# Bidirectional selective-scan mixer, routed expert layers, and time and channel mixing

A Trainium2 kernel in raw Bass, and a series of changes to it. Each change is traced through the code, then its result is given.

The kernel gives each engine its own instruction stream in one block and orders the streams with named semaphores whose counts follow groups, quarters or scan steps. A bidirectional scan phase runs `UNITS` units of `STEPS` steps, then `pe_experts`, `act_experts`, `dve_experts` and `pool_experts` run an expert layer for `f == 0`. A time-mixing phase and a feed-forward phase over `GROUPS` = 8 groups follow, and the expert layer runs again for `f == 1`. Matmul results pass through eight banks of `PS`, which every phase reuses, while `k2` and `sg` alternate between two halves. Token rows leave through indirect DMAs from `rows_out` into `dispatched[f]`, and expert results are added back into `x`.

## The inputs

The reference program's inputs, by name, type and shape:

~~~text
L0_attn_a_x: float32 [16, 256, 128]
L0_attn_a_fwd_in_proj_w: float32 [512, 128]
L0_attn_a_fwd_conv_w: float32 [256, 4]
L0_attn_a_fwd_conv_b: float32 [256]
L0_attn_a_fwd_x_proj_w: float32 [40, 256]
L0_attn_a_fwd_dt_proj_w: float32 [256, 8]
L0_attn_a_fwd_dt_proj_b: float32 [256]
L0_attn_a_fwd_A_log: float32 [256, 16]
L0_attn_a_fwd_D: float32 [256]
L0_attn_a_fwd_out_proj_w: float32 [128, 256]
L0_attn_a_bwd_in_proj_w: float32 [512, 128]
L0_attn_a_bwd_conv_w: float32 [256, 4]
L0_attn_a_bwd_conv_b: float32 [256]
L0_attn_a_bwd_x_proj_w: float32 [40, 256]
L0_attn_a_bwd_dt_proj_w: float32 [256, 8]
L0_attn_a_bwd_dt_proj_b: float32 [256]
L0_attn_a_bwd_A_log: float32 [256, 16]
L0_attn_a_bwd_D: float32 [256]
L0_attn_a_bwd_out_proj_w: float32 [128, 256]
L0_attn_a_ln_gamma: float32 [128]
L0_attn_a_ln_beta: float32 [128]
L0_attn_b_ln1_g: float32 [128]
L0_attn_b_ln1_b: float32 [128]
L0_attn_b_ln2_g: float32 [128]
L0_attn_b_ln2_b: float32 [128]
L0_attn_b_att_time_mix: float32 [1, 1, 128]
L0_attn_b_att_combined_mix: float32 [1, 1, 128]
L0_attn_b_time_decay: float32 [128]
L0_attn_b_time_first: float32 [128]
L0_attn_b_Wk: float32 [128, 128]
L0_attn_b_Wv: float32 [128, 128]
L0_attn_b_Wr: float32 [128, 128]
L0_attn_b_Wo: float32 [128, 128]
L0_attn_b_ffn_time_mix: float32 [1, 1, 128]
L0_attn_b_ffn_combined_mix: float32 [1, 1, 128]
L0_attn_b_Fk: float32 [512, 128]
L0_attn_b_Fv: float32 [128, 512]
L0_attn_b_Fr: float32 [128, 128]
L0_ffn_gate_weight: float32 [8, 128]
L0_ffn_ln_gamma: float32 [128]
L0_ffn_ln_beta: float32 [128]
L0_ffn_wi: float32 [8, 128, 512]
L0_ffn_wo: float32 [8, 512, 128]
L0_ffn_conf_w1: float32 [64, 128]
L0_ffn_conf_b1: float32 [64]
L0_ffn_conf_w2: float32 [1, 64]
L0_ffn_conf_b2: float32 [1]
L0_ffn_comp_w: float32 [1, 128]
L0_ffn_comp_b: float32 [1]
~~~

## The kernel

This version passes the check below. Parts that the changes do not touch are left out, as marked.

~~~python
from contextlib import ExitStack
import concourse.bass as bass
from concourse import mybir
F32 = mybir.dt.float32
BF16 = mybir.dt.bfloat16
I32 = mybir.dt.int32
ALU = mybir.AluOpType
ACT = mybir.ActivationFunctionType
AX = mybir.AxisListType
P = 128
BATCH, T, D = 16, 256, 128
NTOK = BATCH * T
TILES = NTOK // P
GROUPS = 8
TG = TILES // GROUPS
QUARTERS = 4
TQ = TILES // QUARTERS
PAD = 3
TP = T + 2 * PAD
INNER, STATE, TAPS, RANK = 256, 16, 4, 8
HALVES = INNER // P
CB = 4
CT = CB * T
CHUNKS = BATCH // CB
STEPS = HALVES * STATE
LAG = 3
BC = 3 * 2 * STATE
UNITS = 2 * CHUNKS
SCHEDULE = [(("dt", 1, 0), [0]), (("dt", 1, 1), [1]), (("back", 0, 0), [2]), (("back", 0, 1), [3]),
# ... lines 30 to 34 left out
SILU_STEP = 22
def bank_tasks(u):
    def has(task):
        if task[:2] == ("dt", 1):
            return 0 <= u < UNITS
        return 0 < u if task[0] in ("back", "out") else u + 1 < UNITS
    return [(task, steps) for task, steps in SCHEDULE if has(task)]
def bank_count(u):
    return sum(len(bank_tasks(v)) for v in range(-1, u))
EXPERTS, CAP, FF = 8, 256, 512
FT = FF // P
SLOTS = EXPERTS * CAP
STILES = SLOTS // P
SE = CAP // P
ROW = D + 2
CLAMP = 60.0
EPS = 1e-5
COLS = ["conv_b_f0", "conv_b_f1", "conv_b_b0", "conv_b_b1", "dt_b_f0", "dt_b_f1", "dt_b_b0", "dt_b_b1",
        "D_f0", "D_f1", "D_b0", "D_b1", "ffn_g", "ffn_b", "ln1_g", "ln1_b", "ln2_g", "ln2_b",
        "att_tm", "att_cm", "ffn_tm", "ffn_cm", "decay", "first", "lo_mask", "hi_mask"]
COL = {n: i for i, n in enumerate(COLS)}
def layer(nc, x_in, cols_in, alog_in, rows_in, conv_in, inproj_in, xproj_in, dtproj_in, outproj_in, wsq_in,
          fk_in, fv_in, gate_in, wi_in, wo_in, ident_in, sel_in, tri_in, route_in, out):
    dispatched = [nc.dram_tensor(f"dispatched{f}", (SLOTS + NTOK, ROW), F32, kind="Internal").ap() for f in range(2)]
    combined = [nc.dram_tensor(f"combined{f}", (SLOTS + NTOK, D), F32, kind="Internal").ap() for f in range(2)]
    with ExitStack() as ctx:
        def sb(name, shape, dt=F32):
            return ctx.enter_context(nc.sbuf_tensor(name, shape, dt))
        sems = {}
        def sem(name):
            if name not in sems:
                sems[name] = ctx.enter_context(nc.semaphore(name))
            return sems[name]
# ... lines 68 to 91 left out
        PS = ctx.enter_context(nc.psum_tensor("PS", [P, 8, 512], F32))
        def col(name):
            return cols[:, COL[name]:COL[name] + 1]
        def tiles_of(q):
            return slice(TQ * q, TQ * q + TQ)
        inproj = w_misc[:, 0:1024].rearrange("p (r n) -> p r n", r=2)
# ... lines 98 to 101 left out
        def two(k):
            return work[:, 4 * k * CT:4 * (k + 1) * CT].rearrange("p (c h t) -> p c h t", c=2, h=HALVES)
# ... lines 104 to 116 left out
        X = [PS[:, 0:2, :], PS[:, 2:4, :]]
        CB1 = PS[:, 4, :]
        G = PS[:, 5, :]
        Y = PS[:, 6:8, :]
        yo = tokn
        def flat(ap):
            return ap.rearrange("p a n -> p (a n)")
# ... lines 124 to 146 left out
        SETUP = 15
        block = ctx.enter_context(nc.Block())
        def logit_bank(q):
            return PS[:, 2 + q % 2, 0:TQ * EXPERTS].rearrange("p (t e) -> p t e", e=EXPERTS)
        def count_bank(q):
            return PS[:, 4 + q % 2, 0:TQ * EXPERTS].rearrange("p (t e) -> p t e", e=EXPERTS)
        def sp_experts(sp, f):
# ... lines 154 to 161 left out
            for q in range(QUARTERS):
                sp.dma_start(got[:, tiles_of(q), :], src[:, tiles_of(q), :]).then_inc(sem(f"e{f}_got{q}"), 16)
        def act_experts(act, f):
            for i in range(QUARTERS + 2):
                if f == 0 and i < QUARTERS:
                    act.wait_ge(sem("n1_shift"), i + 1)
                    for j in range(TQ * i, TQ * i + TQ):
                        last = nc.scalar.activation(yo[:, j, :], yo[:, j, :], ACT.Identity,
                                                    scale=rstd[:, 0, j:j + 1], bias=shift[:, 0, j:j + 1])
                    last.then_inc(sem("n1_unit"), 1)
                if 0 <= i - 1 < QUARTERS:
                    for g in (2 * i - 2, 2 * i - 1):
                        act.wait_ge(sem(f"e{f}_turned"), g + 1)
                        if g >= 2:
                            act.wait_ge(sem(f"e{f}_logit"), g - 1)
                        nc.scalar.activation(tokT[:, g % 2, :], PS[:, g % 2, :], ACT.Identity, scale=col("ffn_g"),
                                             bias=col("ffn_b")).then_inc(sem(f"e{f}_tokT"), 1)
                if 0 <= i - 2:
                    act.wait_ge(sem(f"e{f}_sub"), i - 1)
                    if i >= 4:
                        act.wait_ge(sem(f"e{f}_den"), i - 3)
                    nc.scalar.activation(rt[2 + i % 2], rt[i % 2], ACT.Exp).then_inc(sem(f"e{f}_prob"), 1)
            for g in range(STILES // TG):
                act.wait_ge(sem(f"e{f}_din"), g + 1)
                nc.scalar.activation(dispT[:, 512 * g:512 * g + 512], PS[:, g % 2, :], ACT.Identity,
                                     scale=col("ffn_g"), bias=col("ffn_b")).then_inc(sem(f"e{f}_dT"), 1)
            for e in range(EXPERTS):
                act.wait_ge(sem(f"e{f}_h"), e + 1)
                if e >= 2:
                    act.wait_ge(sem(f"e{f}_o"), e - 1)
                b = 4 + 2 * (e % 2)
                nc.scalar.activation(hT[:, e % 2].rearrange("p i c -> p (i c)"), flat(PS[:, b:b + 2, :]),
                                     ACT.Gelu).then_inc(sem(f"e{f}_gelu"), 1)
        def pe_experts(pe, f):
            mm = nc.tensor.matmul
            def counts(q):
                pe.wait_ge(sem(f"e{f}_onehot"), q + 1)
                if q >= 2:
                    pe.wait_ge(sem(f"e{f}_index"), q - 1)
                earlier = count_bank(q)
                mm(earlier, tri[:, 0, :], onehot[:, tiles_of(q), :], start=True, stop=False)
                for j in range(TQ * q + TQ - 1):
                    to = slice(max(j + 1, TQ * q), TQ * q + TQ)
                    last = mm(earlier[:, to.start - TQ * q:, :], tri[:, 1, :],
                              onehot[:, j:j + 1, :].broadcast_to([P, to.stop - to.start, EXPERTS]), start=False,
                              stop=(j == TQ * q + TQ - 2))
                last.then_inc(sem(f"e{f}_counts"), 1)
            for q in range(QUARTERS + 1):
                if q < QUARTERS:
                    pe.wait_ge(sem(f"e{f}_out"), q + 1)
                    for g in (2 * q, 2 * q + 1):
                        if g >= 2:
                            pe.wait_ge(sem(f"e{f}_tokT"), g - 1)
                        for i in range(TG):
                            last = nc.tensor.transpose(PS[:, g % 2, D * i:D * i + D], tokn[:, TG * g + i, :],
                                                       ident[:])
                        last.then_inc(sem(f"e{f}_turned"), 1)
                    if q >= 2:
                        pe.wait_ge(sem(f"e{f}_sub"), q - 1)
                    for g in (2 * q, 2 * q + 1):
                        pe.wait_ge(sem(f"e{f}_tokT"), g + 1)
                        for i in range(TG):
                            last = mm(logit_bank(q)[:, TG * (g % 2) + i, :], tokT[:, g % 2, P * i:P * i + P], gateT[:], start=True,
                                      stop=True)
                        last.then_inc(sem(f"e{f}_logit"), 1)
                if q >= 1:
                    counts(q - 1)
            for g in range(STILES // TG):
                pe.wait_ge(sem(f"e{f}_rows{g}"), 16)
                if g >= 2:
                    pe.wait_ge(sem(f"e{f}_dT"), g - 1)
                for i in range(TG):
                    last = nc.tensor.transpose(PS[:, g % 2, D * i:D * i + D], slot_rows[:, TG * g + i, 0:D], ident[:])
                last.then_inc(sem(f"e{f}_din"), 1)
            def second(e):
                pe.wait_ge(sem(f"e{f}_gelu"), e + 1)
                if e == 0:
                    pe.wait_ge(sem("wo_in"), 16)
                if e >= 2:
                    pe.wait_ge(sem(f"e{f}_eo"), e - 1)
                for s in range(SE):
                    for i in range(FT):
                        last = mm(PS[:, 2 + e % 2, D * s:D * s + D], hT[:, e % 2, i, P * s:P * s + P],
                                  wo[:, e, i, :], start=(i == 0), stop=(i == FT - 1))
                last.then_inc(sem(f"e{f}_o"), 1)
            pe.wait_ge(sem("wi_in"), 16)
            pe.wait_ge(sem(f"e{f}_index"), QUARTERS)
            for e in range(EXPERTS):
                pe.wait_ge(sem(f"e{f}_dT"), e // 2 + 1)
                if e >= 2:
                    pe.wait_ge(sem(f"e{f}_gelu"), e - 1)
                for i in range(FT):
                    last = mm(PS[:, 4 + 2 * (e % 2) + i // 2, CAP * (i % 2):CAP * (i % 2) + CAP],
                              wi[:, e, P * i:P * i + P], dispT[:, CAP * e:CAP * e + CAP], start=True, stop=True)
                last.then_inc(sem(f"e{f}_h"), 1)
                if e >= 1:
                    second(e - 1)
            second(EXPERTS - 1)
        def pool_experts(pool, f):
            for i in range(QUARTERS + 3):
                if f == 0 and i < QUARTERS:
                    pool.wait_ge(sem("n1_unit"), i + 1)
                    nc.gpsimd.tensor_tensor(yo[:, tiles_of(i), :], yo[:, tiles_of(i), :],
                                            rows[:, 0:1, :].broadcast_to([P, TQ, D]), ALU.mult).then_inc(
                        sem("n1_gamma"), 1)
                if f == 0 and i < QUARTERS:
                    pool_rstd(pool, "e0", i, slice(0, 2))
                if 0 <= i - 3:
                    pool.wait_ge(sem(f"e{f}_index"), i - 2)
                    for j in range(TQ * (i - 3), TQ * (i - 2)):
                        nc.gpsimd.indirect_dma_start(
                            out=dispatched[f], out_offset=bass.IndirectOffsetOnAxis(ap=put_at[:, j:j + 1], axis=0),
                            in_=rows_out[:, j, :], in_offset=None).then_inc(sem(f"e{f}_put"), 16)
            for e in range(EXPERTS):
                pool.wait_ge(sem(f"e{f}_eo"), e + 1)
                for s in range(SE * e, SE * e + SE):
# ... lines 278 to 280 left out
        def dve_mix(dve, link, name, prev_w, next_w):
            for g in range(GROUPS):
                xg = xm[:, 512 * g:512 * g + 512].rearrange("p (b t) -> p b t", b=2)
                dve.wait_ge(sem(f"{name}_xm0"), g + 1)
                link(nc.vector.scalar_tensor_tensor(out=xg, in0=xT[:, 2 * g:2 * g + 2, PAD - 1:PAD - 1 + T],
                                                    scalar=prev_w, in1=xg, op0=ALU.mult, op1=ALU.add))
                nc.vector.scalar_tensor_tensor(out=xg, in0=xT[:, 2 * g:2 * g + 2, PAD + 1:PAD + 1 + T],
                                               scalar=next_w, in1=xg, op0=ALU.mult, op1=ALU.add).then_inc(
                    sem(f"{name}_xm"), 1)
        def dve_experts(dve, link, f):
# ... lines 291 to 294 left out
            def per_expert(v):
                return v.rearrange("p (t e) -> p t e", e=1).broadcast_to([P, TQ, EXPERTS])
            def choose(q):
                qs = tiles_of(q)
                sub, first = rt[q % 2], rs[q % 2]
                dve.wait_ge(sem(f"e{f}_logit"), 2 * q + 2)
                link(nc.vector.tensor_reduce(mx, logit_bank(q), AX.X, ALU.max))
                if q >= 2:
                    dve.wait_ge(sem(f"e{f}_prob"), q - 1)
                nc.vector.tensor_tensor(sub, logit_bank(q), per_expert(mx), ALU.subtract).then_inc(sem(f"e{f}_sub"), 1)
                dve.wait_ge(sem(f"e{f}_sub"), q + 1)
                link(nc.vector.scalar_tensor_tensor(out=rt[4], in0=sub, scalar=0.0, in1=pri, op0=ALU.is_ge,
                                                    op1=ALU.mult))
                link(nc.vector.tensor_reduce(first, rt[4], AX.X, ALU.max))
                nc.vector.tensor_tensor(onehot[:, qs, :], rt[4], per_expert(first), ALU.is_equal).then_inc(
                    sem(f"e{f}_onehot"), 1)
            def place(q):
                qs = tiles_of(q)
                first = rs[q % 2]
                dve.wait_ge(sem(f"e{f}_onehot"), q + 1)
                dve.wait_ge(sem(f"e{f}_counts"), q + 1)
                link(nc.vector.tensor_tensor(rt[5], count_bank(q), onehot[:, qs, :], ALU.mult))
                link(nc.vector.tensor_reduce(rank, rt[5], AX.X, ALU.add))
                nc.vector.tensor_scalar(keep, rank, float(CAP), None, ALU.is_lt)
                link(nc.vector.scalar_tensor_tensor(out=t1, in0=first, scalar=-float(CAP), in1=rank, op0=ALU.mult,
                                                    op1=ALU.add))
                link(nc.vector.tensor_tensor(t2, t1, token[:, qs], ALU.subtract))
                link(nc.vector.tensor_tensor(t3, t2, keep, ALU.mult))
                link(nc.vector.tensor_tensor(t4, t3, own[:, qs], ALU.add))
                nc.vector.tensor_copy(put_at[:, qs], t4)
                dve.wait_ge(sem(f"e{f}_prob"), q + 1)
                nc.vector.tensor_reduce(t5, rt[2 + q % 2], AX.X, ALU.add).then_inc(sem(f"e{f}_den"), 1)
                dve.wait_ge(sem(f"e{f}_den"), q + 1)
                link(nc.vector.reciprocal(mx, t5))
                nc.vector.tensor_tensor(rows_out[:, qs, D + 1], mx, keep, ALU.mult).then_inc(sem(f"e{f}_index"), 1)
                dve.wait_ge(sem(f"e{f}_index"), q + 1)
            for i in range(0 if f == 0 else 2, QUARTERS + 3):
                if f == 0 and i < QUARTERS:
                    dve.wait_ge(sem("n1_gamma"), i + 1)
                    dve.wait_ge(sem("x_beta"), QUARTERS)
                    link(nc.vector.tensor_tensor(x[:, tiles_of(i), :], x[:, tiles_of(i), :],
                                                 yo[:, tiles_of(i), :], ALU.add))
                    dve_stats(dve, link, "e0", x, i)
                if f == 0 and 0 <= i - 1 < QUARTERS:
                    dve_apply(dve, "e0", x, tokn, i - 1, 1)
                if 0 <= i - 2 < QUARTERS:
                    choose(i - 2)
                if 0 <= i - 3:
                    place(i - 3)
            link(nc.vector.tensor_scalar(shift[:, 1, :], rstd[:, 0, :], 1.0, None, ALU.add))
            link(nc.vector.tensor_tensor(shift[:, 0, :], mv[:, :, 0], rstd[:, 0, :], ALU.mult))
            for j in range(TILES):
                last = nc.vector.tensor_scalar(x[:, j, :], x[:, j, :], shift[:, 1, j:j + 1], shift[:, 0, j:j + 1],
                                               ALU.mult, ALU.subtract)
# ... lines 349 to 358 left out
        def dve_combine(dve, f, q):
            dve.wait_ge(sem(f"e{f}_got{q}"), 16)
            nc.vector.tensor_tensor(x[:, tiles_of(q), :], x[:, tiles_of(q), :], got[:, tiles_of(q), :],
                                    ALU.add).then_inc(sem(f"e{f}_x"), 1)
        def dve_stats(dve, link, name, src, q):
            for j in range(TQ * q, TQ * q + TQ):
                last = nc.vector.bn_stats(stats[:, j, :], src[:, j, :])
            link(last)
            for j in range(TQ * q, TQ * q + TQ):
                last = nc.vector.bn_aggr(mv[:, j, :], stats[:, j, :])
            link(last)
            nc.vector.tensor_scalar(var[:, 0, tiles_of(q)], mv[:, tiles_of(q), 1], EPS, None, ALU.add)
            nc.vector.tensor_scalar(var[:, 1, tiles_of(q)], mv[:, tiles_of(q), 1], 1.0 + EPS, EPS * EPS, ALU.mult,
                                    ALU.add).then_inc(sem(f"{name}_var"), 1)
        def pool_rstd(pool, name, q, which):
            pool.wait_ge(sem(f"{name}_var"), q + 1)
            nc.gpsimd.tensor_tensor(rstd[:, which, tiles_of(q)], var[:, which, tiles_of(q)], minus_half[:, which],
                                    ALU.pow).then_inc(sem(f"{name}_rstd"), 1)
        def dve_apply(dve, name, src, dst, q, which):
            dve.wait_ge(sem(f"{name}_rstd"), q + 1)
            for j in range(TQ * q, TQ * q + TQ):
                last = nc.vector.tensor_scalar(dst[:, j, :], src[:, j, :], mv[:, j, 0:1],
                                               rstd[:, which, j:j + 1], ALU.subtract, ALU.mult)
            last.then_inc(sem(f"{name}_out"), 1)
        def dve_norm(dve, link, name, src, dst, which, before=None):
            for i in range(QUARTERS + 1):
                if i < QUARTERS:
                    if before:
                        before(i)
                    dve_stats(dve, link, name, src, i)
                if i >= 1:
                    dve_apply(dve, name, src, dst, i - 1, which)
            dve.wait_ge(sem(f"{name}_out"), QUARTERS)
        def pe_turn(pe, name, src, ready):
            for g in range(GROUPS):
                if g % 2 == 0:
                    pe.wait_ge(sem(ready), g // 2 + 1)
                if g >= 2:
                    pe.wait_ge(sem(f"{name}_out"), g - 1)
                for i in range(TG):
                    last = nc.tensor.transpose(PS[:, g % 2, D * i:D * i + D], src[:, TG * g + i, :], ident[:])
                last.then_inc(sem(f"{name}_in"), 1)
# ... lines 401 to 406 left out
        def task_number(u, task):
            return bank_count(u) + [t for t, _ in bank_tasks(u)].index(task)
        def block512(q):
            return slice(512 * q, 512 * q + 512)
        def pe_spread(u, row, q, dst):
            return nc.tensor.matmul(dst, sel[:, row, :], parts[:, u % 2, block512(q)], start=True, stop=True)
# ... lines 413 to 421 left out
        def pe_c(pe, s, q):
            u, k = divmod(s, STEPS)
            if s + q > 0:
                pe.wait_ge(sem("m_ccopy"), 2 * s + q)
            pe_spread(u, STATE + k % STATE, q, CB1).then_inc(sem("m_c"), 1)
# ... lines 427 to 445 left out
        def act_c(act, s, q):
            act.wait_ge(sem("m_c"), 2 * s + q + 1)
            if s >= 3:
                act.wait_ge(sem("m_hc"), s - 2)
            nc.scalar.activation(Cs[s % 3][:, block512(q)], CB1, ACT.Copy).then_inc(sem("m_ccopy"), 1)
        def act_leave(act, u, h):
            act.wait_ge(sem("m_ysum"), STEPS * u + STATE * (h + 1))
            nc.scalar.activation(du[:, u % 2, h], flat(Y), ACT.Copy).then_inc(sem("m_yout"), 1)
# ... lines 454 to 503 left out
        def act_bank(act, u, task):
# ... lines 505 to 508 left out
            b = block512(q)
            if kind == "back" or (kind == "out" and u > CHUNKS):
                return
            act.wait_ge(sem("m_g"), number + 1)
# ... lines 513 to 524 left out
            elif kind == "dt":
                h = task[1]
                bias = col(f"dt_b_{d}{h}")
                if v >= 1 and q == 0:
                    act.wait_ge(sem("m_ysum"), STEPS * (v - 1) + STATE * h + 1)
                nc.scalar.activation(aux[h][:, b], G, ACT.Abs, bias=bias)
                nc.scalar.activation(dt[:, v % 2, h, b], G, ACT.Relu, bias=bias).then_inc(sem("m_gfree"), 1)
            else:
                c = u - 1
                if u == 1 and q == 0:
                    act.wait_ge(sem("slots_empty"), 16 * 6)
                nc.scalar.activation(yo[:, TQ * c + 4 * q:TQ * c + 4 * q + 4, :],
                                     G.rearrange("p (t d) -> p t d", d=D), ACT.Copy).then_inc(sem("m_gfree"), 1)
        def act_silu(act, v, t, done):
            act.wait_ge(sem("m_gfree"), task_number(v - 1, ("z", 1, 1)) + 1)
            t2 = t[:, v % 2].rearrange("p h t -> p (h t)")
            nc.scalar.activation(t2, t2, ACT.Silu).then_inc(sem(done), 1)
        def act_decay(act, s):
            u, k = divmod(s, STEPS)
            h, n = divmod(k, STATE)
            rev = u // CHUNKS
            on = slice(0, T - 1) if rev else slice(1, T)
            if n == 0:
                act.wait_ge(sem("m_dt"), 2 * u + h + 1)
            if s >= 3:
                act.wait_ge(sem("m_scan"), s - 2)
            if rev and s - STEPS * CHUNKS < 3:
                act.wait_ge(sem("m_reset"), 1)
            nc.scalar.activation(dA[s % 3].rearrange("p (b t) -> p b t", b=CB)[:, :, on],
                                 dt[:, u % 2, h].rearrange("p (b t) -> p b t", b=CB)[:, :, on], ACT.Exp,
                                 scale=acols[:, rev, h, n:n + 1]).then_inc(sem("m_dA"), 1)
        def act_dx(act, u, h):
            act.wait_ge(sem("m_dt"), 2 * u + h + 1)
            nc.scalar.activation(aux[h], xc[:, u % 2, h], ACT.Copy,
                                 scale=col(f"D_{'fb'[u // CHUNKS]}{h}")).then_inc(sem("m_dx"), 1)
        def act_softplus_exp(act, v, h):
            act.wait_ge(sem("m_gfree"), task_number(v - 1 + h, ("dt", h, 1)) + 1)
            nc.scalar.activation(aux[h], aux[h], ACT.Exp, scale=-1.0).then_inc(sem("m_spexp"), 1)
        def act_softplus_ln(act, v, h):
            act.wait_ge(sem("m_spexp"), 2 * v + h + 1)
            nc.scalar.activation(aux[h], aux[h], ACT.Ln, bias=1.0).then_inc(sem("m_sp"), 1)
        def dve_bank(dve, u, task):
# ... lines 567 to 575 left out
            elif kind == "out" and u > CHUNKS:
                c = u - 1 - CHUNKS
                dve.wait_ge(sem("m_g"), number + 1)
                yc = yo[:, TQ * c + 4 * q:TQ * c + 4 * q + 4, :]
                nc.vector.tensor_tensor(yc, yc, G.rearrange("p (t d) -> p t d", d=D), ALU.add).then_inc(
                    sem("m_gfree"), 1)
        def pool_softplus(pool, v, h):
            pool.wait_ge(sem("m_sp"), 2 * v + h + 1)
            nc.gpsimd.tensor_tensor(dt[:, v % 2, h], dt[:, v % 2, h], aux[h], ALU.add).then_inc(sem("m_dt"), 1)
            pool.wait_ge(sem("m_dt"), 2 * v + h + 1)
            if v >= 2:
# ... lines 587 to 605 left out
        def _(sp):
            for q in range(QUARTERS):
                sp.dma_start(x[:, TQ * q:TQ * q + TQ, :], x_dram[q]).then_inc(sem(f"x_in{q}"), 16)
            s = sem("setup_in")
            for dst, src in (
                (cols[:], cols_in), (acols[:], alog_in), (ident[:], ident_in), (sel[:], sel_in), (tri[:], tri_in),
                (route[:], route_in), (gateT[:], gate_in), (rows[:], rows_in.partition_broadcast(P)),
                (convw, conv_in.partition_broadcast(P)), (inproj, inproj_in),
                (xproj[:, 0], xproj_in[:, 0]), (xproj[:, 1], xproj_in[:, 1]),
                (outproj[:, 0], outproj_in[:, 0]), (outproj[:, 1], outproj_in[:, 1]), (dtproj, dtproj_in),
            ):
                sp.dma_start(dst, src).then_inc(s, 16)
            sp.wait_ge(sem("slots_made"), 1)
            for f in range(2):
                sp.dma_start(dispatched[f][0:SLOTS, :].rearrange("(e p i) d -> p e i d", e=EXPERTS, i=SE),
                             rows_out[:, 0:STILES, :].rearrange("p (e i) d -> p e i d", e=EXPERTS)).then_inc(
                    sem("slots_empty"), 16)
                for i in range(2):
                    sp.dma_start(combined[f][SLOTS * (i + 1):SLOTS * (i + 2), :].rearrange("(s p) d -> p s d", p=P),
                                 rows_out[:, 0:STILES, 0:D]).then_inc(sem("slots_empty"), 16)
            sp.wait_ge(sem("m_split"), UNITS)
            sp.wait_ge(sem("m_gfree"), task_number(UNITS - 1, ("dt", 1, 1)) + 1)
            for q in range(2):
                sp.dma_start(x[:, TQ * q:TQ * q + TQ, :], x_dram[q]).then_inc(sem(f"x_back{q}"), 16)
            sp.wait_ge(sem("m_ysum"), STEPS * UNITS)
            for q in (2, 3):
                sp.dma_start(x[:, TQ * q:TQ * q + TQ, :], x_dram[q]).then_inc(sem(f"x_back{q}"), 16)
            sp.dma_start(wi[:], wi_in).then_inc(sem("wi_in"), 16)
            sp.dma_start(wo[:], wo_in).then_inc(sem("wo_in"), 16)
            sp_experts(sp, 0)
            s = sem("wb_in")
            for dst, src in ((wsq, wsq_in), (fk, fk_in), (fv, fv_in)):
                sp.dma_start(dst, src).then_inc(s, 16)
            sp_experts(sp, 1)
            for q in range(QUARTERS):
                sp.wait_ge(sem("e1_x"), q + 1)
                sp.dma_start(out_dram[q], x[:, TQ * q:TQ * q + TQ, :]).then_inc(sem("stored"), 16)
            sp.wait_ge(sem("stored"), 16 * QUARTERS)
        @block.gpsimd
        def _(pool):
            nc.gpsimd.memset(minus_half[:], -0.5).then_inc(sem("minus_half"), 1)
            pool.wait_ge(sem("minus_half"), 1)
            nc.gpsimd.memset(xT[:, :, 0:PAD], 0.0)
            nc.gpsimd.memset(xT[:, :, PAD + T:TP], 0.0).then_inc(sem("pads_zero"), 1)
            nc.gpsimd.memset(rows_out[:, 0:STILES, :], 0.0).then_inc(sem("rows_zero"), 1)
            for q in range(QUARTERS):
                pool_rstd(pool, "n0", q, 0)
            def add_beta(q):
                pool.wait_ge(sem(f"x_back{q}"), 16)
                xq = x[:, TQ * q:TQ * q + TQ, :]
                nc.gpsimd.tensor_tensor(xq, xq, rows[:, 1:2, :].broadcast_to([P, TQ, D]), ALU.add).then_inc(
                    sem("x_beta"), 1)
            pool.wait_ge(sem("setup_in"), 16 * SETUP)
# ... lines 659 to 662 left out
            for u in range(UNITS):
                for k in range(STEPS):
# ... lines 665 to 671 left out
                    if k == 8:
                        pool_softplus(pool, u, 1)
                    if k == 28 and u + 1 < UNITS:
                        pool_softplus(pool, u + 1, 0)
                    if k in (8, 16) and u == UNITS - 1:
                        add_beta((k - 8) // 8)
            for q in (2, 3):
                add_beta(q)
            pool.wait_ge(sem("slots_empty"), 16 * 6)
            nc.gpsimd.tensor_copy(rows_out[:, :, D], route[:, EXPERTS + TILES:EXPERTS + 2 * TILES]).then_inc(
                sem("own_rows"), 1)
            pool.wait_ge(sem("own_rows"), 1)
            for q in range(QUARTERS):
                pool_rstd(pool, "n1", q, 0)
            for f in range(2):
                pool_experts(pool, f)
                if f == 0:
                    for q in range(QUARTERS):
                        pool_rstd(pool, "n3", q, 1)
                if f == 0:
                    for g in range(GROUPS):
                        pool.wait_ge(sem("b_y"), g + 1)
                        pool.wait_ge(sem("b_sig"), 1)
                        sl = slice(512 * g, 512 * g + 512)
                        nc.gpsimd.tensor_tensor(kvS[:, sl], kvS[:, sl], rS[:, sl], ALU.mult).then_inc(
                            sem("b_sy"), 1)
                    for q in range(QUARTERS):
                        pool_rstd(pool, "n4", q, 0)
                    for g in range(GROUPS):
                        pool.wait_ge(sem("b_relu"), 2 * g + 2)
                        nc.gpsimd.tensor_tensor(k2[:, g % 2, 0:2], k2[:, g % 2, 0:2], k2[:, g % 2, 0:2],
                                                ALU.mult).then_inc(sem("b_sqp"), 1)
                        if g % 2 == 1 and g > 1:
                            pool_rstd(pool, "e1", (g - 3) // 2, slice(0, 2))
                    pool_rstd(pool, "e1", QUARTERS - 1, slice(0, 2))
        @block.scalar
        def _(act):
            act.wait_ge(sem("setup_in"), 16 * SETUP)
            act.wait_ge(sem("pads_zero"), 1)
            act_turn(act, "t0", 1.0, 0.0)
            flat_a = acols[:].rearrange("p r h n -> p (r h n)")
            nc.scalar.activation(flat_a, flat_a, ACT.Exp).then_inc(sem("a_exp"), 1)
            act.wait_ge(sem("a_neg"), 1)
            act.wait_ge(sem("m_zero"), 1)
# ... lines 716 to 725 left out
            for u in range(UNITS):
                for k in range(STEPS):
                    s = STEPS * u + k
                    if k == LAG and u > 0:
                        act_leave(act, u - 1, 1)
                    if k == STATE + LAG:
# ... lines 732 to 734 left out
                    act_c(act, s, 0)
                    silu = k == SILU_STEP and u + 1 < UNITS
                    if silu:
                        act_silu(act, u + 1, sz, "m_gate")
# ... lines 739 to 755 left out
                    if k == 27 and u + 1 < UNITS:
                        act_softplus_ln(act, u + 1, 0)
                    if k == 30 and u + 1 < UNITS:
                        act_dx(act, u + 1, 0)
            act_leave(act, UNITS - 1, 1)
# ... lines 761 to 768 left out
            for g in range(GROUPS):
                act.wait_ge(sem("t3_out"), g + 1)
                nc.scalar.activation(xm[:, 512 * g:512 * g + 512].rearrange("p (b t) -> p b t", b=2),
                                     xT[:, 2 * g:2 * g + 2, PAD:PAD + T], ACT.Copy,
                                     scale=col("att_tm")).then_inc(sem("b_xm0"), 1)
            for g in range(GROUPS):
                sl = slice(512 * g, 512 * g + 512)
                act.wait_ge(sem("b_r"), g + 1)
                nc.scalar.activation(rS[:, sl], PS[:, 4 + g % 2, :], ACT.Copy).then_inc(sem("b_rcopy"), 1)
                act.wait_ge(sem("b_min"), g + 1)
                nc.scalar.activation(kS[:, sl], kS[:, sl], ACT.Exp).then_inc(sem("b_exp"), 1)
            act.wait_ge(sem("b_rcopy"), GROUPS)
            nc.scalar.activation(rS, rS, ACT.Sigmoid).then_inc(sem("b_sig"), 1)
            for g in range(GROUPS):
                act.wait_ge(sem("b_att"), g + 1)
                nc.scalar.activation(r[:, TG * g:TG * g + TG, :].rearrange("p t d -> p (t d)"), PS[:, g % 2, :],
                                     ACT.Copy).then_inc(sem("b_x2"), 1)
            act_turn(act, "t4", col("ln2_g"), col("ln2_b"))
            for g in range(GROUPS):
                act.wait_ge(sem("t4_out"), g + 1)
                nc.scalar.activation(xm[:, 512 * g:512 * g + 512].rearrange("p (b t) -> p b t", b=2),
                                     xT[:, 2 * g:2 * g + 2, PAD:PAD + T], ACT.Copy,
                                     scale=col("ffn_tm")).then_inc(sem("c_xm0"), 1)
            for g in range(GROUPS + 1):
                for i in range(2):
                    if g == GROUPS:
                        continue
                    act.wait_ge(sem("b_fk"), 2 * g + i + 1)
                    if g >= 2:
                        act.wait_ge(sem("b_fv"), g - 1)
                    nc.scalar.activation(k2[:, g % 2, 2 * i:2 * i + 2].rearrange("p i t -> p (i t)"),
                                         flat(PS[:, 2 * i:2 * i + 2, :]), ACT.Relu).then_inc(sem("b_relu"), 1)
                if g == 0:
                    continue
                act.wait_ge(sem("b_fv"), g)
                if g >= 3:
                    act.wait_ge(sem("b_x3"), g - 2)
                nc.scalar.activation(sg[:, (g - 1) % 2, :], PS[:, 5, :], ACT.Sigmoid).then_inc(sem("b_gate"), 1)
            act_experts(act, 1)
        @block.tensor
        def _(pe):
            pe.wait_ge(sem("setup_in"), 16 * SETUP)
            pe_turn(pe, "t0", r, "n0_out")
            pe.wait_ge(sem("t0_out"), GROUPS)
            pe.wait_ge(sem("m_weights"), 1)
            mm = nc.tensor.matmul
            for task, steps in bank_tasks(-1):
                for part in range(len(steps)):
# ... lines 817 to 838 left out
            pe.wait_ge(sem("wb_in"), 16 * 3)
            pe_turn(pe, "t3", tokn, "n3_out")
            for g in range(GROUPS):
                rhs = xm[:, 512 * g:512 * g + 512]
# ... lines 843 to 848 left out
                for w, name in enumerate(("b_k", "b_v", "b_r")):
                    mm(PS[:, 2 * w + g % 2, :], wsq[:, w, :], rhs, start=True, stop=True).then_inc(sem(name), 1)
            pe.wait_ge(sem("b_kv"), GROUPS)
            for g in range(GROUPS):
                pe.wait_ge(sem("b_sy"), g + 1)
                if g >= 2:
                    pe.wait_ge(sem("b_x2"), g - 1)
                for i in range(TG):
                    t0 = PAD + P * (i % 2)
                    dst = PS[:, g % 2, D * i:D * i + D]
                    mm(dst, xT[:, 2 * g + i // 2, t0:t0 + P], ident[:], start=True, stop=False)
                    last = mm(dst, kvS[:, 512 * g + P * i:512 * g + P * i + P], wsq[:, 3, :], start=False, stop=True)
                last.then_inc(sem("b_att"), 1)
            pe.wait_ge(sem("b_x2"), GROUPS)
            pe_turn(pe, "t4", tokn, "n4_out")
            def hidden(g):
                pe.wait_ge(sem("c_xm"), g + 1)
                if g == 0:
                    pe.wait_ge(sem("t4_out"), GROUPS)
                    pe.wait_ge(sem("b_rcopy"), GROUPS)
                for i in range(2):
                    if g >= 1:
                        pe.wait_ge(sem("b_relu"), 2 * g + i - 1)
                    for j in range(2):
                        last = mm(PS[:, 2 * i + j, :], fk[:, P * (2 * i + j):P * (2 * i + j) + P],
                                  xm[:, 512 * g:512 * g + 512], start=True, stop=True)
                    last.then_inc(sem("b_fk"), 1)
            def value(g):
                pe.wait_ge(sem("b_sqp"), g + 1)
                pe.wait_ge(sem("b_sqv"), g + 1)
                if g >= 1:
                    pe.wait_ge(sem("b_x3"), g)
                    pe.wait_ge(sem("b_gate"), g)
                for i in range(TG):
                    t0 = PAD + P * (i % 2)
                    o = slice(D * i, D * i + D)
                    for j in range(FT):
                        mm(PS[:, 4, o], k2[:, g % 2, j, P * i:P * i + P], fv[:, j, :], start=(j == 0),
                           stop=(j == FT - 1))
                    mm(PS[:, 5, o], xm[:, 512 * g + P * i:512 * g + P * i + P], wsq[:, 4, :], start=True, stop=True)
                    last = nc.tensor.transpose(PS[:, 6, o], xT[:, 2 * g + i // 2, t0:t0 + P], ident[:])
                last.then_inc(sem("b_fv"), 1)
            for g in range(GROUPS + 1):
                if g < GROUPS:
                    hidden(g)
                if g >= 1:
                    value(g - 1)
            pe.wait_ge(sem("b_relu"), 2 * GROUPS)
            pe.wait_ge(sem("b_x3"), GROUPS)
            pe.wait_ge(sem("b_gate"), GROUPS)
            pe_experts(pe, 1)
        @block.vector
        def _(dve):
            chain = [0]
            def link(ins):
                chain[0] += 1
                ins.then_inc(sem("dve_chain"), 1)
                dve.wait_ge(sem("dve_chain"), chain[0])
            dA4 = [v.rearrange("p (b t) -> p b t", b=CB) for v in dA]
# ... lines 908 to 922 left out
            for u in range(UNITS):
                rev = u // CHUNKS
                way = slice(None, None, -1) if rev else slice(None)
                if u == CHUNKS:
                    dve.wait_ge(sem("m_scan"), STEPS * u)
# ... lines 928 to 930 left out
                for k in range(STEPS):
# ... lines 932 to 947 left out
                    nc.vector.tensor_tensor_scan(hs[:, s % 3, way], dA[s % 3][:, way], xk[:, way], 0.0,
                                                 ALU.mult, ALU.add).then_inc(sem("m_scan"), 1)
            for task, _ in bank_tasks(UNITS):
                dve_bank(dve, UNITS, task)
# ... lines 952 to 961 left out
            def combine(q):
                dve_combine(dve, 0, q)
                dve.wait_ge(sem("e0_x"), q + 1)
# ... lines 965 to 973 left out
            link(nc.vector.memset(edT, 0.0))
            link(nc.vector.tensor_scalar(edT[:, :, 1:T], edT[:, :, 1:T], small[:, 3:4], None, ALU.add))
            for g in range(GROUPS):
                sl = slice(512 * g, 512 * g + 512)
                dve.wait_ge(sem("b_k"), g + 1)
                nc.vector.tensor_scalar(kS[:, sl], PS[:, g % 2, :], CLAMP, None, ALU.min).then_inc(sem("b_min"), 1)
# ... lines 980 to 988 left out
            for m in range(CHUNKS):
                sl = slice(CT * m, CT * m + CT)
                nc.vector.tensor_tensor_scan(a3[:, sl], ed, kvS[:, sl], 0.0, ALU.mult, ALU.add)
                last = nc.vector.tensor_tensor_scan(b3[:, sl], ed, kS[:, sl], 0.0, ALU.mult, ALU.add)
            link(last)
            def seqs(ap):
                return ap.rearrange("p (b t) -> p b t", b=BATCH)
            for cur, prev in ((kvS, a3), (kS, b3)):
                nc.vector.tensor_scalar(seqs(cur)[:, :, 0:1], seqs(cur)[:, :, 0:1], small[:, 4:5], None, ALU.mult)
                last = nc.vector.scalar_tensor_tensor(
                    out=seqs(cur)[:, :, 1:T], in0=seqs(cur)[:, :, 1:T], scalar=small[:, 4:5],
                    in1=seqs(prev)[:, :, 0:T - 1], op0=ALU.mult, op1=ALU.add)
            link(last)
            for g in range(GROUPS):
                sl = slice(512 * g, 512 * g + 512)
                link(nc.vector.reciprocal(kS[:, sl], kS[:, sl]))
                nc.vector.tensor_tensor(kvS[:, sl], kvS[:, sl], kS[:, sl], ALU.mult).then_inc(sem("b_y"), 1)
            dve_norm(dve, link, "n4", r, tokn, 0, before=lambda q: dve.wait_ge(sem("b_x2"), 2 * q + 2))
            dve_mix(dve, link, "c", mix[:, 2:3], mix[:, 3:4])
            for g in range(GROUPS + 1):
                if g < GROUPS:
                    dve.wait_ge(sem("b_relu"), 2 * g + 2)
                    nc.vector.tensor_tensor(k2[:, g % 2, 2:4], k2[:, g % 2, 2:4], k2[:, g % 2, 2:4],
                                            ALU.mult).then_inc(sem("b_sqv"), 1)
                if g == 0:
                    continue
                c = g - 1
                dve.wait_ge(sem("b_gate"), g)
                xg = x[:, TG * c:TG * c + TG, :].rearrange("p t d -> p (t d)")
                link(nc.vector.tensor_tensor(sg[:, c % 2, :], sg[:, c % 2, :], PS[:, 4, :], ALU.mult))
                link(nc.vector.tensor_tensor(xg, xg, sg[:, c % 2, :], ALU.add))
                nc.vector.tensor_tensor(xg, xg, PS[:, 6, :], ALU.add).then_inc(sem("b_x3"), 1)
                if c % 2 == 1:
                    dve.wait_ge(sem("b_x3"), g)
                    dve_stats(dve, link, "e1", x, c // 2)
                    if c > 1:
                        dve_apply(dve, "e1", x, tokn, c // 2 - 1, 1)
            dve_apply(dve, "e1", x, tokn, QUARTERS - 1, 1)
            nc.vector.tensor_copy(rows_out[:, :, D], route[:, EXPERTS + TILES:EXPERTS + 2 * TILES])
            dve_experts(dve, link, 1)
            for q in range(QUARTERS):
                dve_combine(dve, 1, q)
def kernel(**inputs):
    import numpy as np
    import ml_dtypes
    import concourse.bacc as bacc
    from concourse.bass_utils import run_bass_kernel_spmd
    A, B, F = "L0_attn_a_", "L0_attn_b_", "L0_ffn_"
    w = {k: np.asarray(v) for k, v in inputs.items()}
    dirs = ("fwd_", "bwd_")
    def halves(name):
        return [w[A + d + name][P * h:P * h + P] for d in dirs for h in range(HALVES)]
# ... lines 1041 to 1046 left out
    def xproj(d):
        v = w[A + d + "x_proj_w"]
        return np.concatenate([v[RANK:]] * 3 + [v[:RANK]], axis=0).T.reshape(HALVES, P, 104).transpose(1, 0, 2)
# ... lines 1050 to 1057 left out
    route = np.concatenate([np.tile(np.arange(EXPERTS, 0, -1), (P, 1)), tok, SLOTS + tok, spare],
# ... lines 1059 to 1083 left out
    args = [nc.dram_tensor(k, v.shape, mybir.dt.from_np(v.dtype), kind="ExternalInput").ap()
            for k, v in arrays.items()]
    args.append(nc.dram_tensor("out", (BATCH, T, D), F32, kind="ExternalOutput").ap())
# ... lines 1087 to 1089 left out
~~~

## The check

Each version is built for the chip and then run in the instruction-level simulator with its race detector on. The run must end, and the outputs must be finite and agree with the reference within bounds. A version can fail by a data race (a PSUM bank conflict among them), a semaphore race, a deadlock, NaN or inf, wrong values, a read of memory that it has not written, or a refusal by the build. The simulator fills memory that was never written with NaN and refuses most reads of bytes that still belong to an earlier tile.

## Change 1, to the kernel above

~~~diff
--- before.py
+++ after.py
@@ -789,21 +789,17 @@
                 nc.scalar.activation(xm[:, 512 * g:512 * g + 512].rearrange("p (b t) -> p b t", b=2),
                                      xT[:, 2 * g:2 * g + 2, PAD:PAD + T], ACT.Copy,
                                      scale=col("ffn_tm")).then_inc(sem("c_xm0"), 1)
-            for g in range(GROUPS + 1):
+            for g in range(GROUPS):
                 for i in range(2):
-                    if g == GROUPS:
-                        continue
                     act.wait_ge(sem("b_fk"), 2 * g + i + 1)
                     if g >= 2:
                         act.wait_ge(sem("b_fv"), g - 1)
                     nc.scalar.activation(k2[:, g % 2, 2 * i:2 * i + 2].rearrange("p i t -> p (i t)"),
                                          flat(PS[:, 2 * i:2 * i + 2, :]), ACT.Relu).then_inc(sem("b_relu"), 1)
-                if g == 0:
-                    continue
-                act.wait_ge(sem("b_fv"), g)
-                if g >= 3:
-                    act.wait_ge(sem("b_x3"), g - 2)
-                nc.scalar.activation(sg[:, (g - 1) % 2, :], PS[:, 5, :], ACT.Sigmoid).then_inc(sem("b_gate"), 1)
+                act.wait_ge(sem("b_fv"), g + 1)
+                if g >= 2:
+                    act.wait_ge(sem("b_x3"), g - 1)
+                nc.scalar.activation(sg[:, g % 2, :], PS[:, 5, :], ACT.Sigmoid).then_inc(sem("b_gate"), 1)
             act_experts(act, 1)
         @block.tensor
         def _(pe):
~~~

ACT now computes the Sigmoid of group `g` directly after that group's two Relus, instead of after the Relus of group `g + 1`. Two things are to be checked: whether ACT's `b_fv` wait for `g + 1` can be met by PE, which issues `hidden(g + 1)` before `value(g)`, and whether the `b_x3` wait still protects the half of `sg` being overwritten.

PE issues `hidden(g + 1)` and then `value(g)`, whose end raises `b_fv` to `g + 1`. The `b_relu` waits in `hidden(g + 1)` ask for counts `2g + 1` and `2g + 2`. ACT issues both Relus of group `g` before `act.wait_ge(sem("b_fv"), g + 1)`, so both counts arrive. `value(g)` needs `b_sqp` and `b_sqv` at `g + 1`, which Pool and DVE make from `b_relu` at `2g + 2`. It also needs `b_gate` and `b_x3` at `g`, which rest on the Sigmoid of group `g - 1`, earlier on ACT. Pool's `pool_rstd` in trips 3, 5 and 7 uses an `e1_var` count from DVE's trip `g - 1`, which rests on the Sigmoid of `g - 2`, and the `dve_apply` in DVE's trip `g + 1` waits for the `e1_rstd` count of that same Pool pass. Every wait points backwards on ACT.

Sigmoid `g` overwrites `sg[:, g % 2, :]`, last used by group `g - 2`. DVE multiplies into that half, adds it to `xg` through `link`, and then increments `b_x3`, to `g - 1` for that group. ACT waits for `g - 1`, so both uses are complete. Groups 0 and 1 have no earlier user in the loop.

Verdict: it passes the check.

Result: the version passed the check.

## Change 2, on top of change 1

~~~diff
--- before.py
+++ after.py
@@ -264,8 +264,8 @@
                     nc.gpsimd.tensor_tensor(yo[:, tiles_of(i), :], yo[:, tiles_of(i), :],
                                             rows[:, 0:1, :].broadcast_to([P, TQ, D]), ALU.mult).then_inc(
                         sem("n1_gamma"), 1)
-                if f == 0 and i < QUARTERS:
-                    pool_rstd(pool, "e0", i, slice(0, 2))
+                if i < QUARTERS:
+                    pool_rstd(pool, f"e{f}", i, slice(0, 2))
                 if 0 <= i - 3:
                     pool.wait_ge(sem(f"e{f}_index"), i - 2)
                     for j in range(TQ * (i - 3), TQ * (i - 2)):
@@ -328,15 +328,16 @@
                 link(nc.vector.reciprocal(mx, t5))
                 nc.vector.tensor_tensor(rows_out[:, qs, D + 1], mx, keep, ALU.mult).then_inc(sem(f"e{f}_index"), 1)
                 dve.wait_ge(sem(f"e{f}_index"), q + 1)
-            for i in range(0 if f == 0 else 2, QUARTERS + 3):
-                if f == 0 and i < QUARTERS:
-                    dve.wait_ge(sem("n1_gamma"), i + 1)
-                    dve.wait_ge(sem("x_beta"), QUARTERS)
-                    link(nc.vector.tensor_tensor(x[:, tiles_of(i), :], x[:, tiles_of(i), :],
-                                                 yo[:, tiles_of(i), :], ALU.add))
-                    dve_stats(dve, link, "e0", x, i)
-                if f == 0 and 0 <= i - 1 < QUARTERS:
-                    dve_apply(dve, "e0", x, tokn, i - 1, 1)
+            for i in range(QUARTERS + 3):
+                if i < QUARTERS:
+                    if f == 0:
+                        dve.wait_ge(sem("n1_gamma"), i + 1)
+                        dve.wait_ge(sem("x_beta"), QUARTERS)
+                        link(nc.vector.tensor_tensor(x[:, tiles_of(i), :], x[:, tiles_of(i), :],
+                                                     yo[:, tiles_of(i), :], ALU.add))
+                    dve_stats(dve, link, f"e{f}", x, i)
+                if 0 <= i - 1 < QUARTERS:
+                    dve_apply(dve, f"e{f}", x, tokn, i - 1, 1)
                 if 0 <= i - 2 < QUARTERS:
                     choose(i - 2)
                 if 0 <= i - 3:
@@ -701,9 +702,6 @@
                         pool.wait_ge(sem("b_relu"), 2 * g + 2)
                         nc.gpsimd.tensor_tensor(k2[:, g % 2, 0:2], k2[:, g % 2, 0:2], k2[:, g % 2, 0:2],
                                                 ALU.mult).then_inc(sem("b_sqp"), 1)
-                        if g % 2 == 1 and g > 1:
-                            pool_rstd(pool, "e1", (g - 3) // 2, slice(0, 2))
-                    pool_rstd(pool, "e1", QUARTERS - 1, slice(0, 2))
         @block.scalar
         def _(act):
             act.wait_ge(sem("setup_in"), 16 * SETUP)
@@ -855,9 +853,8 @@
                     mm(dst, xT[:, 2 * g + i // 2, t0:t0 + P], ident[:], start=True, stop=False)
                     last = mm(dst, kvS[:, 512 * g + P * i:512 * g + P * i + P], wsq[:, 3, :], start=False, stop=True)
                 last.then_inc(sem("b_att"), 1)
-            pe.wait_ge(sem("b_x2"), GROUPS)
             pe_turn(pe, "t4", tokn, "n4_out")
-            def hidden(g):
+            for g in range(GROUPS):
                 pe.wait_ge(sem("c_xm"), g + 1)
                 if g == 0:
                     pe.wait_ge(sem("t4_out"), GROUPS)
@@ -869,7 +866,6 @@
                         last = mm(PS[:, 2 * i + j, :], fk[:, P * (2 * i + j):P * (2 * i + j) + P],
                                   xm[:, 512 * g:512 * g + 512], start=True, stop=True)
                     last.then_inc(sem("b_fk"), 1)
-            def value(g):
                 pe.wait_ge(sem("b_sqp"), g + 1)
                 pe.wait_ge(sem("b_sqv"), g + 1)
                 if g >= 1:
@@ -882,16 +878,8 @@
                         mm(PS[:, 4, o], k2[:, g % 2, j, P * i:P * i + P], fv[:, j, :], start=(j == 0),
                            stop=(j == FT - 1))
                     mm(PS[:, 5, o], xm[:, 512 * g + P * i:512 * g + P * i + P], wsq[:, 4, :], start=True, stop=True)
-                    last = nc.tensor.transpose(PS[:, 6, o], xT[:, 2 * g + i // 2, t0:t0 + P], ident[:])
+                    last = mm(PS[:, 6, o], xT[:, 2 * g + i // 2, t0:t0 + P], ident[:], start=True, stop=True)
                 last.then_inc(sem("b_fv"), 1)
-            for g in range(GROUPS + 1):
-                if g < GROUPS:
-                    hidden(g)
-                if g >= 1:
-                    value(g - 1)
-            pe.wait_ge(sem("b_relu"), 2 * GROUPS)
-            pe.wait_ge(sem("b_x3"), GROUPS)
-            pe.wait_ge(sem("b_gate"), GROUPS)
             pe_experts(pe, 1)
         @block.vector
         def _(dve):
@@ -1001,25 +989,16 @@
                 nc.vector.tensor_tensor(kvS[:, sl], kvS[:, sl], kS[:, sl], ALU.mult).then_inc(sem("b_y"), 1)
             dve_norm(dve, link, "n4", r, tokn, 0, before=lambda q: dve.wait_ge(sem("b_x2"), 2 * q + 2))
             dve_mix(dve, link, "c", mix[:, 2:3], mix[:, 3:4])
-            for g in range(GROUPS + 1):
-                if g < GROUPS:
-                    dve.wait_ge(sem("b_relu"), 2 * g + 2)
-                    nc.vector.tensor_tensor(k2[:, g % 2, 2:4], k2[:, g % 2, 2:4], k2[:, g % 2, 2:4],
-                                            ALU.mult).then_inc(sem("b_sqv"), 1)
-                if g == 0:
-                    continue
-                c = g - 1
-                dve.wait_ge(sem("b_gate"), g)
-                xg = x[:, TG * c:TG * c + TG, :].rearrange("p t d -> p (t d)")
-                link(nc.vector.tensor_tensor(sg[:, c % 2, :], sg[:, c % 2, :], PS[:, 4, :], ALU.mult))
-                link(nc.vector.tensor_tensor(xg, xg, sg[:, c % 2, :], ALU.add))
+            for g in range(GROUPS):
+                dve.wait_ge(sem("b_relu"), 2 * g + 2)
+                nc.vector.tensor_tensor(k2[:, g % 2, 2:4], k2[:, g % 2, 2:4], k2[:, g % 2, 2:4],
+                                        ALU.mult).then_inc(sem("b_sqv"), 1)
+                dve.wait_ge(sem("b_gate"), g + 1)
+                xg = x[:, TG * g:TG * g + TG, :].rearrange("p t d -> p (t d)")
+                link(nc.vector.tensor_tensor(sg[:, g % 2, :], sg[:, g % 2, :], PS[:, 4, :], ALU.mult))
+                link(nc.vector.tensor_tensor(xg, xg, sg[:, g % 2, :], ALU.add))
                 nc.vector.tensor_tensor(xg, xg, PS[:, 6, :], ALU.add).then_inc(sem("b_x3"), 1)
-                if c % 2 == 1:
-                    dve.wait_ge(sem("b_x3"), g)
-                    dve_stats(dve, link, "e1", x, c // 2)
-                    if c > 1:
-                        dve_apply(dve, "e1", x, tokn, c // 2 - 1, 1)
-            dve_apply(dve, "e1", x, tokn, QUARTERS - 1, 1)
+            dve.wait_ge(sem("b_x3"), GROUPS)
             nc.vector.tensor_copy(rows_out[:, :, D], route[:, EXPERTS + TILES:EXPERTS + 2 * TILES])
             dve_experts(dve, link, 1)
             for q in range(QUARTERS):
~~~

The feed-forward loops on PE and DVE lose their one-group skew, the `e1` normalization moves into the expert functions, and several PE waits go. Two things are to be checked: whether ACT's last `b_x2` copies from PS banks 0 and 1 are ordered before `t4`'s first transposes, and whether `e1_out` orders the last `b_relu`, `b_gate` and `b_x3` readers before `pe_experts` writes PS.

The `b_att` loop writes group `g` into `PS[:, g % 2, :]`, and ACT's copy of it into `r` increments `b_x2`. PE's wait there is for `g - 1`, so group 7 has seen 6: the copies of groups 0 to 5. Group 6 lies in bank 0, and its copy makes the seventh count. `pe_turn(pe, "t4", tokn, "n4_out")` starts in bank 0 after `n4_out` reaches 1. In `dve_norm` that increment comes in trip 1, after `b_x2` waits for 2 and 4. The chain therefore brings 4, and PE's own wait 6. ACT can still be reading group 6 from bank 0 when the first transpose writes it. The Trainium skill's PSUM page says that two engines in one bank and quadrant collide without arbitration.

At the second place DVE waits for `b_x3` at 8 before `dve_experts`, and group 7's increment follows `b_gate` at 8. PE's own `b_sqp` and `b_sqv` waits at 8 follow `b_relu` at 16. `e1_out` covers those readers, so the race is the one on bank 0.

Verdict: it fails with a data race.

Result: the version failed with a data race.

~~~text
PsumBankConflict: PSUM bank conflict (core 0): PE WRITE(PS) and the earlier Activation READ(PS) both use PSUM bank 0, partitions 0-31, and nothing orders them: the earlier instruction is Activation instruction #1108 and engine PE is only synchronized with Activation instructions through #1107. Two engines may not access one 2048-byte PSUM bank within the same 32-partition quadrant at the same time, reads included and whether or not their bytes overlap (here partitions 0-127 on Activation and 0-127 on PE): the bank is one single-ported RAM per partition and the hardware does not arbitrate. On trn2 the NEFF runs to completion and NRT reports TRAINIUM_NC_ERROR_TYPE_PSUM_COLLISION (NRT_EXEC_COMPLETED_WITH_ERR, code 1004), a colliding read can return corrupted data and a colliding Activation or DVE write is mostly dropped; measured for every pairing of a PE write, an Activation read or write and a DVE read or write in one block, clean across quadrants and across banks. Order the two with a semaphore wait, or put them on different banks. (neuron-cc's scheduler fences such pairs, in a pass concourse does not run; Tile serializes the accesses to each PSUM bank.)
[cut]
~~~

## Change 3, to the kernel above

~~~diff
--- before.py
+++ after.py
@@ -328,15 +328,16 @@
                 link(nc.vector.reciprocal(mx, t5))
                 nc.vector.tensor_tensor(rows_out[:, qs, D + 1], mx, keep, ALU.mult).then_inc(sem(f"e{f}_index"), 1)
                 dve.wait_ge(sem(f"e{f}_index"), q + 1)
-            for i in range(0 if f == 0 else 2, QUARTERS + 3):
-                if f == 0 and i < QUARTERS:
-                    dve.wait_ge(sem("n1_gamma"), i + 1)
-                    dve.wait_ge(sem("x_beta"), QUARTERS)
-                    link(nc.vector.tensor_tensor(x[:, tiles_of(i), :], x[:, tiles_of(i), :],
-                                                 yo[:, tiles_of(i), :], ALU.add))
-                    dve_stats(dve, link, "e0", x, i)
-                if f == 0 and 0 <= i - 1 < QUARTERS:
-                    dve_apply(dve, "e0", x, tokn, i - 1, 1)
+            for i in range(QUARTERS + 3):
+                if i < QUARTERS:
+                    if f == 0:
+                        dve.wait_ge(sem("n1_gamma"), i + 1)
+                        dve.wait_ge(sem("x_beta"), QUARTERS)
+                        link(nc.vector.tensor_tensor(x[:, tiles_of(i), :], x[:, tiles_of(i), :],
+                                                     yo[:, tiles_of(i), :], ALU.add))
+                    dve_stats(dve, link, f"e{f}", x, i)
+                if 0 <= i - 1 < QUARTERS:
+                    dve_apply(dve, f"e{f}", x, tokn, i - 1, 1)
                 if 0 <= i - 2 < QUARTERS:
                     choose(i - 2)
                 if 0 <= i - 3:
~~~

`dve_experts` now runs `dve_stats` and `dve_apply` for `f == 1` too, while the feed-forward loop keeps its own `e1` calls. Two things are to be checked: whether PE's reads of `tokn`, released by `e1_out` counts, are ordered against every `dve_apply` write of the same tiles, and whether the `e1_var` and `e1_rstd` counts pair each `var` write and `rstd` read with the intended Pool pass.

In the feed-forward loop `dve_apply(dve, "e1", x, tokn, c // 2 - 1, 1)` runs at `c` = 3, 5 and 7, and once more follows the loop, so `e1_out` is 4 before `dve_experts(dve, link, 1)`. PE's waits `pe.wait_ge(sem(f"e{f}_out"), q + 1)` are then all open, and its transposes read `tokn` from tile 0. Trip 1 of the new loop calls `dve_apply` for quarter 0 and writes tiles 0 to 7 again. The wait before that write is `e1_rstd` at 1, a Pool count already at 4. The loop's wait for PE's `e1_logit` stands in `choose(0)`, in trip 2. PE's read of tile 0 and DVE's write of it are unordered, which is a data race.

The new `dve_stats` raise `e1_var` from 4 to 8, while the repeated applies pair with the four old Pool passes. DVE has seen `e1_rstd` at 4, so Pool's reads of `var` are finished. `x` is unchanged, so the rewrite stores equal values, but the race detector refuses the unordered pair all the same.

Verdict: it fails with a data race.

Result: the version failed with a data race.

~~~text
RaceCondition: Single-core race (core 0)
WRITE(rows_out) without proper synchronization with prior op READ(rows_out) which is PE instruction #4345, but this WRITE is only synchronized with PE instructions through #4344.
Prior Instruction I-10368 :  PE Matmult wait:S[e1_out]>=1 out=[dt.float32@PS_set:[[4096, 128], [1, 128]]] in=[dt.float32@ident_set:[[128, 128], [1, 128]], dt.float32@rows_out_set:[[4160, 128], [1, 128]]] start_tensor_calc=True stop_tensor_calc=True is_transpose=True tile_size=(128, 128) tile_position=(0, 0) 
[cut]
~~~

## Change 4, to the kernel above

~~~diff
--- before.py
+++ after.py
@@ -328,15 +328,16 @@
                 link(nc.vector.reciprocal(mx, t5))
                 nc.vector.tensor_tensor(rows_out[:, qs, D + 1], mx, keep, ALU.mult).then_inc(sem(f"e{f}_index"), 1)
                 dve.wait_ge(sem(f"e{f}_index"), q + 1)
-            for i in range(0 if f == 0 else 2, QUARTERS + 3):
-                if f == 0 and i < QUARTERS:
-                    dve.wait_ge(sem("n1_gamma"), i + 1)
-                    dve.wait_ge(sem("x_beta"), QUARTERS)
-                    link(nc.vector.tensor_tensor(x[:, tiles_of(i), :], x[:, tiles_of(i), :],
-                                                 yo[:, tiles_of(i), :], ALU.add))
-                    dve_stats(dve, link, "e0", x, i)
-                if f == 0 and 0 <= i - 1 < QUARTERS:
-                    dve_apply(dve, "e0", x, tokn, i - 1, 1)
+            for i in range(QUARTERS + 3):
+                if i < QUARTERS:
+                    if f == 0:
+                        dve.wait_ge(sem("n1_gamma"), i + 1)
+                        dve.wait_ge(sem("x_beta"), QUARTERS)
+                        link(nc.vector.tensor_tensor(x[:, tiles_of(i), :], x[:, tiles_of(i), :],
+                                                     yo[:, tiles_of(i), :], ALU.add))
+                    dve_stats(dve, link, f"e{f}", x, i)
+                if 0 <= i - 1 < QUARTERS:
+                    dve_apply(dve, f"e{f}", x, tokn, i - 1, 1)
                 if 0 <= i - 2 < QUARTERS:
                     choose(i - 2)
                 if 0 <= i - 3:
@@ -531,8 +532,6 @@
                 nc.scalar.activation(dt[:, v % 2, h, b], G, ACT.Relu, bias=bias).then_inc(sem("m_gfree"), 1)
             else:
                 c = u - 1
-                if u == 1 and q == 0:
-                    act.wait_ge(sem("slots_empty"), 16 * 6)
                 nc.scalar.activation(yo[:, TQ * c + 4 * q:TQ * c + 4 * q + 4, :],
                                      G.rearrange("p (t d) -> p t d", d=D), ACT.Copy).then_inc(sem("m_gfree"), 1)
         def act_silu(act, v, t, done):
~~~

`dve_experts` now runs `dve_stats` and `dve_apply` for `f == 1` as well, and ACT's `slots_empty` wait before its first `yo` copy is removed. Two things are to be checked: whether the DMAs reading zeros from `rows_out` are ordered before ACT writes `yo`, and whether every `dve_apply` write of `tokn` for `e1` is ordered against the PE transposes that `e1_out` releases.

SP issues six DMAs from `rows_out[:, 0:STILES, ...]`, one into `dispatched[f]` and two into `combined[f]` for each `f`. Each adds 16 to `slots_empty`, so 96 means that all have landed. `yo = tokn` has to be the token part of `rows_out`, although its definition is not printed: the puts send `rows_out[:, j, :]`, `D` token columns and then columns `D` and `D + 1`, and under the name `rows_out` the printed lines write those token columns only with Pool's zeros. ACT's first copy, at `u` = 1 and `q` = 0, writes tiles 0 to 3, inside the 16 tiles being read. The wait remaining before it is `act.wait_ge(sem("m_g"), number + 1)`, which counts PE's results in `G`. Pool's wait for 96 follows its unit loop. The Trainium skill's DMA page makes the full completion count the evidence that a DMA is done. Any of the six DMAs, the fourth, into `dispatched[1]`, among them, can still be reading zeros while ACT overwrites them: a data race.

The second place fails too. The feed-forward loop leaves `e1_out` at 4, opening PE's transposes, and `dve_experts` rewrites `tokn` behind an `e1_rstd` wait already met. The scan units run before that phase, so the `rows_out` race is met first.

Verdict: it fails with a data race.

Result: the version failed with a data race.

~~~text
RaceCondition: Single-core race (core 0)
WRITE(rows_out) without proper synchronization with prior op READ(rows_out) that updates slots_empty to 64, but this WRITE only waited on slots_empty >= 0. The prior op is SDMA packets on HWDGE queue of SP (qSPDynamicHW) engines 0,1,2,3,4,5,6,7,8,9,10,11,12,13,14,15 (#22 on engine 0).
Prior Instruction I-75 :  SP DMACopy out=[dt.float32@dispatched1_set:[[260, 128], [33280, 8], [1, 260]]] in=[dt.float32@rows_out_set:[[4160, 128], [260, 8], [1, 260]]] queue=qSPDynamicHW mode=Copy oob_is_err=True cce_op=AluOpType.bypass single_packet=False ant_dge_precooked=True  update:S[slots_empty]+=16
[cut]
~~~
